# A change to a kernel

A Trainium2 kernel in raw Bass. Each change is traced through the code before it is run; then its result is given, and at the end why.

## The inputs

From the reference program:

~~~python
kernel_name = 'mk_macaron_d1_jaxref_r8_5de910'
_drawn_inputs = setup_inputs
def setup_inputs(seed: int=0):
    np.random.seed(seed)
    _w = jnp.asarray
    def _L0_attn_setup():
        import jax, jax.numpy as jnp
        import numpy as np
        BATCH, SEQ, D_MODEL, STATE_DIM = (8, 256, 128, 128)
        def _cayley_circulant_eigenvalues(a_params, n):
            half_n = n // 2
            a_full = jnp.zeros((n,), dtype=a_params.dtype)
            a_full = a_full.at[1:half_n].set(a_params[:half_n - 1])
            a_full = a_full.at[half_n + 1:].set(-a_params[:half_n - 1][::-1])
            omega = jnp.fft.fft(a_full).imag
            w2 = omega * omega
            denom = 1.0 + w2
            return ((1.0 - w2) / denom + 1j * (-2.0 * omega / denom)).astype(jnp.complex64)
        key = jax.random.key(seed)
        k1, k2, k3, k4 = jax.random.split(key, 4)
        u = jax.random.normal(k1, (BATCH, SEQ, D_MODEL), dtype=jnp.float32)
        a_params = jax.random.normal(k2, (STATE_DIM // 2,), dtype=jnp.float32) * 0.1
        B_w = jax.random.normal(k3, (STATE_DIM, D_MODEL), dtype=jnp.float32) / np.sqrt(D_MODEL).astype(np.float32)
        C_w = jax.random.normal(k4, (D_MODEL, STATE_DIM), dtype=jnp.float32) / np.sqrt(STATE_DIM).astype(np.float32)
        D = jnp.zeros((D_MODEL,), dtype=jnp.float32)
        return {'u': u, 'a_params': a_params, 'B_w': B_w, 'C_w': C_w, 'D': D}
    _L0_attn_in = _L0_attn_setup()
    def _L0_ffn_setup():
        import jax, jax.numpy as jnp
        import numpy as np
        B, S, D = (4, 256, 128)
        E = 8
        F = 512
        T = B * S
        CAP = 160
        key = jax.random.key(seed)
        k1, k2, k3, k4 = jax.random.split(key, 4)
        inputs = jax.random.normal(k1, (B, S, D), dtype=jnp.float32)
        gate_w = jax.random.normal(k2, (D, E), dtype=jnp.float32) / np.sqrt(D)
        w1 = jax.random.normal(k3, (E, D, F), dtype=jnp.float32) / np.sqrt(D)
        w2 = jax.random.normal(k4, (E, F, D), dtype=jnp.float32) / np.sqrt(F)
        return {'inputs': inputs, 'gate_w': gate_w, 'w1': w1, 'w2': w2}
    _L0_ffn_in = _L0_ffn_setup()
    _d = {'L0_attn_u': _L0_attn_in['u'], 'L0_attn_a_params': _L0_attn_in['a_params'], 'L0_attn_B_w': _L0_attn_in['B_w'], 'L0_attn_C_w': _L0_attn_in['C_w'], 'L0_attn_D': _L0_attn_in['D'], 'L0_ffn_gate_w': _L0_ffn_in['gate_w'], 'L0_ffn_w1': _L0_ffn_in['w1'], 'L0_ffn_w2': _L0_ffn_in['w2']}
    _x0 = _d['L0_attn_u']
    _d['L0_attn_u'] = jax.random.normal(jax.random.fold_in(jax.random.key(seed), 1), (8, 512, 128), dtype=_x0.dtype)
    del _x0
    return _d
def setup_inputs(seed=0):
    import zlib
    import numpy as np
    out = dict(_drawn_inputs(seed))
    spreads = {'L0_attn_D': (0.0, 0.8)}
    factors = {}
    for name, (base, spread) in spreads.items():
        noise = np.random.default_rng([zlib.crc32(name.encode()), seed]).standard_normal(out[name].shape)
        drawn = base * np.exp(spread * noise) if base else spread * noise
        out[name] = jnp.asarray(drawn.astype(out[name].dtype))
    for name, factor in factors.items():
        out[name] = (out[name] * factor).astype(out[name].dtype)
    return out
~~~

## The kernel

This version passes the check below. Parts that the changes do not touch are left out, as marked.

~~~python
import concourse.bass as bass
from concourse import mybir
from contextlib import ExitStack
def macaron_moe_ssm_kernel(nc, x_in, x_turned, a_params, b_w, c_w_turned, d_skip, gate_w, w1, w2,
                           const_center, const_early, const_late, out):
    F32, F16, BF16, I16, I32, U32 = (mybir.dt.float32, mybir.dt.float16, mybir.dt.bfloat16, mybir.dt.int16,
                                     mybir.dt.int32, mybir.dt.uint32)
    ALU, ACT, AX = mybir.AluOpType, mybir.ActivationFunctionType, mybir.AxisListType.X
    NB, SEQ, D = x_in.shape
    E, _, F = w1.shape
    P = 128
    T = NB * SEQ
    TB = SEQ // P
    NT = T // P
    CAP = 160
    SLOTS = E * CAP
    NS = SLOTS // P
    FC = F // P
    HC = FC // 2
    Q = 32
    SW = 64
    NSTRIP = SLOTS // SW
    PIECES = [[(0, NB)], [(0, 2), (2, 6), (6, NB)]]
    TURNED = [(0, 4), (4, NB - 1)]
    HALF = NT // 2
    ROUTE_FROM = PIECES[1][0][1] + 1
    SKIP = 2.0 * T
    EPS = 1e-5
    ctx = ExitStack()
    with ctx:
        def sb(name, shape, dt=F32):
            return ctx.enter_context(nc.sbuf_tensor(name, shape, dt))
        def sem(name):
            return ctx.enter_context(nc.semaphore(name))
        bank = [ctx.enter_context(nc.psum_tensor(f"bank{i}", [P, 512], F32)) for i in range(8)]
# ... lines 36 to 39 left out
        def part(n):
            at[0] += n
            return ce[:, at[0] - n:at[0]]
# ... lines 43 to 54 left out
        eps = sb("eps", [P, 1])
# ... lines 56 to 59 left out
        gate = sb("gate", [P, E])
# ... lines 61 to 64 left out
        x1 = sb("x1", [P, NT, D])
        x2 = sb("x2", [P, NT, D])
# ... lines 67 to 92 left out
        xcT = sb("xcT", [P, SLOTS])
        gstat = sb("gstat", [P, NS, 6])
        gmv = sb("gmv", [P, NS, 2])
        gsd = sb("gsd", [P, NS])
        table_load = sb("table_load", [P, 2])
        grs = sb("grs", [P, NS])
        lg = sb("lg", [P, NS, E])
        lgx = sb("lgx", [P, NS])
        pe_ = sb("prob_e", [P, NS, E])
        psm = sb("prob_sum", [P, NS])
        prc = sb("prob_rc", [P, NS])
        gscale = sb("gscale", [P, NS])
# ... lines 105 to 112 left out
        g1 = sb("g1", [P, D + E])
# ... lines 114 to 131 left out
        x1_dram = nc.dram_tensor("x1_scratch", [T, D], F32, kind="Internal").ap()
        x_rows = x_in.rearrange("b s d -> (b s) d")
        out_rows = out.rearrange("b s d -> (b s) d")
        def tiles(rows, b):
            return rows[b * SEQ:(b + 1) * SEQ, :].rearrange("(c p) d -> p c d", p=P)
        warm_set, eps_set, place_set, d_center = sem("warm_set"), sem("eps_set"), sem("place_set"), sem("d_center")
        d_early, d_late, d_gate, d_par, d_bw, d_cw, d_dsk = (sem(f"d_{n}") for n in
                                                             ("early", "late", "gate", "par", "bw", "cw", "dsk"))
        d_w1 = [sem(f"d_w1_{i}") for i in range(2)]
        d_w2 = [sem(f"d_w2_{i}") for i in range(2)]
# ... lines 142 to 152 left out
        def piece(n, k):
            return n * len(PIECES[0]) + k
        PITCH = D + E
        def last_y(c):
            b, at_ = (bank[4], c * PITCH) if c < TB - 1 else (bank[5], 0)
            return b[:, at_:at_ + PITCH]
        def hot_parts(n, k):
            t0, t1 = (b * TB for b in PIECES[n][k])
            return [(t0, (t0 + t1) // 2), ((t0 + t1) // 2, t1)] if n == 0 else [(t0, t1)]
        def parts_before(n, k):
            return sum(len(hot_parts(m, j)) for m in range(2) for j in range(len(PIECES[m])) if (m, j) < (n, k))
        marked, ranked, rank_read, hot, placed, indexed = (sem(n) for n in ("marked", "ranked", "rank_read", "hot",
                                                                            "placed", "indexed"))
        centered, slotT_ps, slotT_sb, slot_logits = (sem(n) for n in ("centered", "slotT_ps", "slotT_sb", "slot_logits"))
        gsd_r, lg_r, pe_r = (sem(n) for n in ("gsd_r", "lg_r", "pe_r"))
        h_ps, h_sb, eo_ps, eo_sb, row_ps, row_sb = (sem(n) for n in ("h_ps", "h_sb", "eo_ps", "eo_sb", "row_ps",
                                                                     "row_sb"))
        svar, ssd_r, snb_r, u_r, ud_r, w_r = (sem(n) for n in ("svar", "ssd_r", "snb_r", "u_r", "ud_r", "w_r"))
        wT_ps, wT_sb = sem("wT_ps"), sem("wT_sb")
        uT_ps, uT_sb, v_ps, vq_sb, va_r, vb_r, z_r = (sem(n) for n in ("uT_ps", "uT_sb", "v_ps", "vq_sb", "va_r",
                                                                       "vb_r", "z_r"))
        zc_r, zs_r, y_ps, x2_r = (sem(n) for n in ("zc_r", "zs_r", "y_ps", "x2_r"))
        def experts_before(j):
            return -(-(j + 1) * P // CAP)
        def tiles_before(e):
            return -(-(e + 1) * CAP // P)
        def steps(text):
            return [(word[0], int(word[1])) for word in text.split()]
        pe_steps = steps("i0 x1 i1 x2 u0 i2 d0 i3 u1 i4 l0 l1 u2 i5 d1 i6 i7 l2 l3 l4 l5 u3 i8 i9 d2 l6 l7 l8 l9 "
                         "u4 o0 o1 d3 u5 o2 o3 d4 o4 u6 o5 d5 u7 o6 d6 o7 d7 o8 o9")
        dve_steps = steps("i0 i1 i2 i3 i4 d0 i5 i6 i7 i8 d1 i9 d2 l0 f0 o0 o1 d3 p7 "
                          "o2 o3 d4 p8 o4 o5 d5 o6 d6 o7 d7 o8 o9")
        act_steps = steps("i0 i1 u0 i2 i3 u1 i4 u2 i5 i6 i7 u3 i8 i9 g0 e0 u4 u5 u6 u7")
        block = ctx.enter_context(nc.Block())
        @block.sync
        def _(sp):
            sp.dma_start(center[:, :], const_center).then_inc(d_center, 16)
            for b in range(NB):
                sp.dma_start(xt[:, b * SEQ:(b + 1) * SEQ], x_turned[:, b * SEQ:(b + 1) * SEQ]).then_inc(d_xt[b], 16)
            sp.dma_start(bw[:, :], b_w).then_inc(d_bw, 16)
            sp.dma_start(cwT[:, :], c_w_turned).then_inc(d_cw, 16)
            sp.dma_start(cl[:, :], const_late).then_inc(d_late, 16)
            for i in range(2):
                h = slice(i * E // 2, (i + 1) * E // 2)
                sp.dma_start(w1s[:, h, :], w1[h].rearrange("e d f -> d e f")).then_inc(d_w1[i], 16)
                for e in range(i * E // 2, (i + 1) * E // 2):
                    sp.dma_start(w2s[:, e, :, :], w2[e].rearrange("(c p) d -> p c d", p=P)).then_inc(d_w2[i], 16)
            sp.dma_start(dsk[:, :], d_skip.partition_broadcast(P)).then_inc(d_dsk, 16)
            sp.wait_ge(d_gather[NS - 1], 16)
            sp.dma_start(x1_dram, x_rows).then_inc(d_fill, 16)
            sp.wait_ge(d_fill, 16)
            sp.wait_ge(d_scatter, 16 * NS)
            for b in range(NB):
                sp.dma_start(x1[:, b * TB:(b + 1) * TB, :], tiles(x1_dram, b)).then_inc(d_x1[b], 16)
            for b in range(NB):
                sp.wait_ge(x2_r, b + 1)
                sp.dma_start(tiles(out_rows, b), x2[:, b * TB:(b + 1) * TB, :]).then_inc(d_out, 16)
            sp.wait_ge(d_out, 16 * NB)
            sp.wait_ge(d_scatter, 16 * NS * 2)
        @block.gpsimd
        def _(pool):
            links = [0]
            def link(ins):
                links[0] += 1
                ins.then_inc(pool_chain, 1)
                pool.wait_ge(pool_chain, links[0])
            nc.gpsimd.memset(eps[:, :], EPS).then_inc(eps_set, 1)
            for n in range(2):
                for mask in restart[n]:
# ... lines 222 to 225 left out
            nc.gpsimd.tensor_copy(tri_bf[:, :], tri_less_one).then_inc(pool_set, 1)
            nc.gpsimd.tensor_copy(strip_no[:, :, :], iota_strip.unsqueeze(2).broadcast_to([P, NSTRIP, NT]))
            nc.gpsimd.tensor_copy(token_half[:, :], token_code).then_inc(pool_set, 1)
            nc.gpsimd.memset(xg[:, :, :], 0.0).then_inc(pool_set, 1)
            def gather(n):
                pool.wait_ge(indexed, n + 1)
                pool.wait_ge(pool_set, 3)
                if n == 1:
                    pool.wait_ge(d_out, 16 * NB)
                    pool.wait_ge(row_sb, NS)
                for j in range(NS):
                    pool.indirect_dma_start(xg[:, j, :], None, (x_rows, out_rows)[n],
                                            bass.IndirectOffsetOnAxis(ap=tok[:, j:j + 1], axis=0),
                                            bounds_check=T - 1, oob_is_err=False).then_inc(d_gather[j], 16)
            def scatter(n):
                if n == 0:
                    pool.wait_ge(d_fill, 16)
                for j in range(NS):
                    pool.wait_ge(row_sb, n * NS + j + 1)
                    pool.indirect_dma_start((x1_dram, out_rows)[n],
                                            bass.IndirectOffsetOnAxis(ap=tok[:, j:j + 1], axis=0),
                                            xnew[:, j, :], None,
                                            bounds_check=T - 1, oob_is_err=False).then_inc(d_scatter, 16)
# ... lines 249 to 252 left out
            def skip_product(b):
                pool.wait_ge(u_r, b + 1)
                if b >= 1:
                    pool.wait_ge(w_r, b)
                nc.gpsimd.tensor_tensor(ud[:, :, :], u[:, b % 2, :, :],
                                        dsk[:, :].unsqueeze(1).broadcast_to([P, TB, D]), ALU.mult).then_inc(ud_r, 1)
            def skip_sum(b):
                pool.wait_ge(ud_r, b + 1)
                if b >= 2:
                    pool.wait_ge(x2_r, b - 1)
                nc.gpsimd.tensor_tensor(w[:, b % 2, :, :], ud[:, :, :], x1[:, b * TB:(b + 1) * TB, :],
                                        ALU.add).then_inc(w_r, 1)
            def turn_back(b):
                pool.wait_ge(vq_sb, b + 1)
                if b >= 1:
                    pool.wait_ge(z_r, b)
                nc.gpsimd.tensor_tensor(vb[:, :], vq[:, :], st[:, 0:SEQ], ALU.mult).then_inc(vb_r, 1)
            def turn_forth(b):
                pool.wait_ge(z_r, b + 1)
                if b >= 2:
                    pool.wait_ge(y_ps, b - 1)
                nc.gpsimd.tensor_tensor(zs[:, b % 2, :], z[:, :], st[:, 0:SEQ], ALU.mult).then_inc(zs_r, 1)
            for i in range(-1, NB):
                if i >= 0:
# ... lines 277 to 286 left out
        def _(act):
            act.dma_start(gate[:, :], gate_w).then_inc(d_gate, 16)
            act.dma_start(ce[:, :], const_early).then_inc(d_early, 16)
            act.dma_start(par[:, :], a_params.rearrange("(n o) -> n o", o=1)).then_inc(d_par, 16)
            act.wait_ge(eps_set, 1)
            nc.scalar.activation(table_load[:, 0:1], eps[:, 0:1], ACT.Sqrt)
            act.wait_ge(d_early, 16)
            nc.scalar.copy(place_no[:, :, :], iota_place.unsqueeze(2).broadcast_to([P, SW, NT])).then_inc(place_set, 1)
            for k, (b0, b1) in enumerate(TURNED):
                rows = (b1 - b0) * Q
                act.wait_ge(lgT_ps, k + 1)
                nc.scalar.copy(lgT[0:rows, k, :], bank[2 + k][0:rows, :]).then_inc(lgT_sb, 1)
            act.wait_ge(set_ps, 1)
            nc.scalar.copy(g1[:, 0:D], bank[4][:, 0:P])
            nc.scalar.copy(g2[:, 0:D], bank[4][:, P:2 * P])
            nc.scalar.copy(bt[:, :], bank[6][:, 0:2 * P]).then_inc(tables, 1)
            act.wait_ge(set_ps, 2)
            nc.scalar.copy(gT[:, :], bank[4][:, 0:2 * P]).then_inc(tables, 1)
            act.wait_ge(set_ps, 3)
            nc.scalar.copy(g1[:, D:D + E], bank[4][:, 0:E])
            nc.scalar.copy(g2[:, D:D + E], bank[4][:, E:2 * E]).then_inc(tables, 1)
            def copy_xT(b):
                act.wait_ge(xT_ps, b + 1)
                if b >= 2:
                    act.wait_ge(logits, len(TURNED) + 1 + b - 1)
                nc.scalar.copy(xT[:, b % 2, :], bank[1][:, :]).then_inc(xT_sb, 1)
            def slots(n):
                def slot_in(j):
                    act.wait_ge(slotT_ps, n * NS + j + 1)
                    nc.scalar.copy(xcT[:, j * P:(j + 1) * P],
                                   bank[j % 2][:, 0:P]).then_inc(slotT_sb, 1)
                def relu(e):
                    for half in range(2):
                        act.wait_ge(h_ps, n * 2 * E + 2 * e + half + 1)
                        if e >= 2:
                            act.wait_ge(eo_ps, n * E + e - 1)
                        nc.scalar.activation(hT[:, e % 2, half * HC:(half + 1) * HC, :],
                                             bank[4 + half][:, 0:HC * CAP]
                                             .rearrange("p (c s) -> p c s", c=HC), ACT.Relu).then_inc(h_sb, 1)
                for kind, i in act_steps:
                    if kind == "i":
                        slot_in(i)
                    elif kind == "g":
                        act.wait_ge(centered, n * NS + NS)
                        nc.scalar.activation(gsd[:, :], gmv[:, :, 1], ACT.Sqrt, bias=eps[:, 0:1]).then_inc(gsd_r, 1)
                        nc.scalar.activation(table_load[:, 1:2], eps[:, 0:1], ACT.Exp)
                    elif kind == "e":
                        act.wait_ge(lg_r, n + 1)
                        nc.scalar.activation(pe_[:, :, :], lg[:, :, :], ACT.Exp).then_inc(pe_r, 1)
                    else:
                        relu(i)
            slots(0)
            def deviation(b):
                act.wait_ge(svar, b + 1)
                if b >= 2:
                    act.wait_ge(snb_r, b - 1)
                nc.scalar.activation(ssd[:, b % 2, :], smv[:, b % 2, :, 1], ACT.Sqrt, bias=eps[:, 0:1]).then_inc(ssd_r, 1)
            def normalise(b):
                act.wait_ge(snb_r, b + 1)
                if b >= 2:
                    act.wait_ge(ud_r, b - 1)
                    act.wait_ge(uT_ps, b - 1)
                for c in range(TB):
                    ins = nc.scalar.activation(u[:, b % 2, c, :], x1[:, b * TB + c, :], ACT.Identity,
                                               bias=snb[:, b % 2, c:c + 1], scale=srs[:, b % 2, c:c + 1])
                ins.then_inc(u_r, 1)
            for i in range(-2, NB + 2):
                if 0 <= i < NB:
                    act.wait_ge(v_ps, i + 1)
                    if i >= 1:
                        act.wait_ge(vb_r, i)
                    nc.scalar.copy(vq[:, :], bank[5][:, :]).then_inc(vq_sb, 1)
                if i + 2 < NB:
                    deviation(i + 2)
                if 0 <= i + 1 < NB:
                    act.wait_ge(uT_ps, i + 2)
                    if i >= 1:
                        act.wait_ge(v_ps, i)
                    nc.scalar.copy(uT[:, (i + 1) % 2, :], bank[0][:, :]).then_inc(uT_sb, 1)
                if i + 2 < NB:
                    normalise(i + 2)
                if i == NB - 1:
                    act.wait_ge(wT_ps, 1)
                    act.wait_ge(v_ps, NB - 1)
                    nc.scalar.copy(uT[:, NB % 2, :], bank[0][:, :]).then_inc(wT_sb, 1)
                if 0 <= i - 1 < NB - 1:
# ... lines 373 to 375 left out
        def _(dve):
            links = [0]
            def link(ins):
                links[0] += 1
                ins.then_inc(dve_chain, 1)
                dve.wait_ge(dve_chain, links[0])
            V = nc.vector
# ... lines 383 to 387 left out
            def eigenvalues():
                dve.wait_ge(omega_ps, 1)
                link(V.tensor_copy(om[:, 0:1], bank[5][:, E:E + 1]))
                link(V.tensor_tensor(om[:, 1:2], om[:, 0:1], om[:, 0:1], ALU.mult))
                link(V.tensor_scalar(om[:, 2:3], om[:, 1:2], 1.0, None, ALU.add))
                link(V.reciprocal(om[:, 3:4], om[:, 2:3]))
                link(V.tensor_scalar(om[:, 2:3], om[:, 1:2], -1.0, 1.0, ALU.mult, ALU.add))
                V.memset(ct[:, 0:1], 1.0)
                V.memset(st[:, 0:1], 0.0)
                V.tensor_tensor(ct[:, 1:2], om[:, 2:3], om[:, 3:4], ALU.mult)
                link(V.scalar_tensor_tensor(st[:, 1:2], om[:, 0:1], -2.0, om[:, 3:4], ALU.mult, ALU.mult))
            def powers(first, last):
                for level in range(first, last):
                    m = 1 << level
                    V.tensor_scalar(tmp[:, 0, 0:m], st[:, 1:m + 1], st[:, m:m + 1], None, ALU.mult)
                    link(V.tensor_scalar(tmp[:, 1, 0:m], ct[:, 1:m + 1], st[:, m:m + 1], None, ALU.mult))
                    V.scalar_tensor_tensor(ct[:, m + 1:2 * m + 1], ct[:, 1:m + 1], ct[:, m:m + 1], tmp[:, 0, 0:m],
                                           ALU.mult, ALU.subtract)
                    link(V.scalar_tensor_tensor(st[:, m + 1:2 * m + 1], st[:, 1:m + 1], ct[:, m:m + 1],
                                                tmp[:, 1, 0:m], ALU.mult, ALU.add))
            def rate(logits_in, t0, wd):
                ts = slice(t0, t0 + wd)
                def by_batch(a):
                    return a.rearrange("p (b c) e -> p b c e", c=TB)
                link(V.reduce_max(top[:, ts].rearrange("p (b c) -> p b c", c=TB), logits_in, axis=AX))
                return V.tensor_tensor(by_batch(is_top[:, ts, :]), logits_in,
                                       by_batch(top[:, ts].unsqueeze(2).broadcast_to([P, wd, E])), ALU.is_equal)
            def choose(n, k, t0, wd):
                first = PIECES[n][k][0] * TB
                ts = slice(t0, t0 + wd)
                link(V.tensor_tensor(key[:, ts, :], is_top[:, ts, :],
                                     rev_bf[:, :].unsqueeze(1).broadcast_to([P, wd, E]), ALU.mult))
                link(V.reduce_max(top_key[:, ts], key[:, ts, :], axis=AX))
                return V.tensor_tensor(chosen[n][k][:, :, t0 - first:t0 - first + wd].rearrange("p e t -> p t e"),
                                       key[:, ts, :], top_key[:, ts].unsqueeze(2).broadcast_to([P, wd, E]), ALU.is_equal)
            def plain(a, wd):
                return a[:, 0:wd * E].rearrange("p (b c e) -> p b c e", c=TB, e=E)
            def mark(n, k, parts=(True, True)):
                b0, b1 = PIECES[n][k]
                if n == 0:
# ... lines 428 to 440 left out
                else:
                    wd = (b1 - b0) * TB
                    dve.wait_ge(logits, len(TURNED) + 1 + b1)
                    if parts[0]:
                        link(rate(plain(bank[2 + k % 2], wd), b0 * TB, wd))
                    if not parts[1]:
                        return
                    link(choose(n, k, b0 * TB, wd))
                count_up(n, k)
            def count_up(n, k):
                V.tensor_tensor_scan(counted[n][k][:, :, :].rearrange("p e t -> p (e t)"),
                                     restart[n][k][:, :, :].rearrange("p e t -> p (e t)"),
                                     chosen[n][k][:, :, :].rearrange("p e t -> p (e t)"), 0.0,
                                     ALU.mult, ALU.add).then_inc(marked, 1)
            def make_hot(n, k, parts=(True, True)):
                b0, b1 = PIECES[n][k]
                wd = (b1 - b0) * TB
                ts = slice(b0 * TB, b1 * TB)
                if parts[0]:
                    dve.wait_ge(ranked, piece(n, k) + 1)
                    if n == 0:
                        dve.wait_ge(pool_set, 2)
                        dve.wait_ge(place_set, 1)
                    rank = bank[2 + k % 2][:, 0:wd * E].rearrange("p (e t) -> p e t", e=E)
                    V.tensor_tensor(own_count[:, :, ts], rank, chosen[n][k][:, :, :], ALU.mult).then_inc(rank_read, 1)
                    dve.wait_ge(rank_read, piece(n, k) + 1)
                    link(V.reduce_sum(count[:, ts], own_count[:, :, ts].rearrange("p e t -> p t e"), axis=AX))
                    V.tensor_scalar(over[:, ts], count[:, ts], CAP + 0.5, SKIP, ALU.is_gt, ALU.mult)
                    link(V.scalar_tensor_tensor(slot_f[:, ts], top_key[:, ts], -float(CAP), count[:, ts],
                                                ALU.mult, ALU.add))
                    link(V.scalar_tensor_tensor(slot_i[:, ts], slot_f[:, ts], float(SLOTS - 1), over[:, ts],
                                                ALU.add, ALU.add))
# ... lines 473 to 475 left out
                if not parts[1]:
                    return
                link(V.tensor_tensor(hot_strip[:, :, ts], split_i[:, 1, ts].unsqueeze(1).broadcast_to([P, NSTRIP, wd]),
                                     strip_no[:, :, ts], ALU.is_equal))
                V.tensor_tensor(hot_tok[:, :, ts], hot_strip[:, :, ts],
                                token_half[:, ts].unsqueeze(1).broadcast_to([P, NSTRIP, wd]), ALU.mult)
                for t0, t1 in hot_parts(n, k):
                    V.tensor_tensor(hot_place[:, :, t0:t1],
                                    split_i[:, 0, t0:t1].unsqueeze(1).broadcast_to([P, SW, t1 - t0]),
                                    place_no[:, :, t0:t1], ALU.is_equal).then_inc(hot, 1)
            def index(n):
                code = bank[7][0:SW, 0:NSTRIP]
                dve.wait_ge(placed, n + 1)
                V.tensor_scalar(unfilled[:, :], code, 0.0, SKIP / (HALF * P), ALU.is_equal, ALU.mult)
                link(V.tensor_scalar(below[:, :], code, -1.0, -1.0, ALU.mult, ALU.add))
                V.scalar_tensor_tensor(tok_low[:, :], code, -1.0, below[:, :], ALU.add, ALU.max)
                link(V.scalar_tensor_tensor(tok_high[:, :], code, 0.0, unfilled[:, :], ALU.is_lt, ALU.add))
                if n == 1:
                    dve.wait_ge(d_scatter, 16 * NS)
                for r in range(P // SW):
                    ins = V.scalar_tensor_tensor(tok[r * SW:(r + 1) * SW, :], tok_high[:, r::P // SW], float(HALF * P),
                                                 tok_low[:, r::P // SW], ALU.mult, ALU.add)
                ins.then_inc(indexed, 1)
            def slots(n):
                def slot_in(j):
                    dve.wait_ge(d_gather[j], 16 * (n + 1))
                    link(V.bn_stats(gstat[:, j, :], xg[:, j, :]))
                    link(V.bn_aggr(gmv[:, j, :], gstat[:, j, :]))
                    ins = V.tensor_scalar(xc[:, j, :], xg[:, j, :], gmv[:, j, 0:1], None, ALU.subtract)
                    ins.then_inc(centered, 1)
                def half_prob():
                    dve.wait_ge(gsd_r, n + 1)
                    link(V.reciprocal(grs[:, :], gsd[:, :]))
                    dve.wait_ge(slot_logits, n + 1)
                    link(V.tensor_tensor(lg[:, :, :], bank[2][:, 0:NS * E].rearrange("p (t e) -> p t e", e=E),
                                         grs[:, :].unsqueeze(2).broadcast_to([P, NS, E]), ALU.mult))
                    link(V.reduce_max(lgx[:, :], lg[:, :, :], axis=AX))
                    V.tensor_tensor(lg[:, :, :], lg[:, :, :], lgx[:, :].unsqueeze(2).broadcast_to([P, NS, E]),
                                    ALU.subtract).then_inc(lg_r, 1)
                def half_prob_end():
                    dve.wait_ge(pe_r, n + 1)
                    link(V.reduce_sum(psm[:, :], pe_[:, :, :], axis=AX))
                    link(V.reciprocal(prc[:, :], psm[:, :]))
                    link(V.scalar_tensor_tensor(gscale[:, :], grs[:, :], 0.5, prc[:, :], ALU.mult, ALU.mult))
                for kind, i in dve_steps:
                    if kind == "i":
                        slot_in(i)
                    elif kind == "l":
                        half_prob()
                    elif kind == "d":
                        dve.wait_ge(eo_ps, n * E + i + 1)
                        V.tensor_copy(eoT[:, i * CAP:(i + 1) * CAP], bank[6 + i % 2][:, 0:CAP]).then_inc(eo_sb, 1)
                    elif kind == "f":
                        half_prob_end()
                    elif kind == "p":
                        if n == 0:
                            powers(i, i + 1)
                    else:
                        dve.wait_ge(row_ps, n * NS + i + 1)
                        V.scalar_tensor_tensor(xnew[:, i, :], bank[2 + i % 2][:, 0:P],
                                               gscale[:, i:i + 1], xg[:, i, :], ALU.mult, ALU.add).then_inc(row_sb, 1)
            eigenvalues()
            dve.wait_ge(pool_set, 1)
            for k in range(len(PIECES[0])):
                mark(0, k)
                powers(1, 2)
                make_hot(0, k)
            powers(2, 3)
            index(0)
            powers(3, 7)
            slots(0)
            def stats(b):
                dve.wait_ge(d_x1[b], 16)
                for c in range(TB):
                    ins = V.bn_stats(sstat[:, b % 2, c, :], x1[:, b * TB + c, :])
                link(ins)
                if b >= 2:
                    dve.wait_ge(ssd_r, b - 1)
                for c in range(TB):
                    ins = V.bn_aggr(smv[:, b % 2, c, :], sstat[:, b % 2, c, :])
                ins.then_inc(svar, 1)
            def shift(b):
                dve.wait_ge(svar, b + 1)
                dve.wait_ge(ssd_r, b + 1)
                if b >= 2:
                    dve.wait_ge(u_r, b - 1)
                link(V.reciprocal(srs[:, b % 2, :], ssd[:, b % 2, :]))
                V.scalar_tensor_tensor(snb[:, b % 2, :], smv[:, b % 2, :, 0], -1.0, srs[:, b % 2, :],
                                       ALU.mult, ALU.mult).then_inc(snb_r, 1)
            def add_back(b):
                dve.wait_ge(y_ps, b + 1)
                dve.wait_ge(w_r, b + 1)
                V.tensor_tensor(x2[:, b * TB:(b + 1) * TB, :], bank[6][:, :].rearrange("p (c d) -> p c d", c=TB),
                                w[:, b % 2, :, :], ALU.add).then_inc(x2_r, 1)
            def finish_last():
                y3 = bank[4][:, 0:(TB - 1) * PITCH].rearrange("p (c d) -> p c d", c=TB - 1)
                t0 = (NB - 1) * TB
                V.tensor_tensor(x2[:, t0:t0 + TB - 1, :], y3[:, :, 0:D], w[:, (NB - 1) % 2, 0:TB - 1, :], ALU.add)
                V.tensor_tensor(x2[:, t0 + TB - 1, :], bank[5][:, 0:D], w[:, (NB - 1) % 2, TB - 1, :],
                                ALU.add).then_inc(x2_r, 1)
            def mark_last():
                b0, b1 = PIECES[1][-1]
                wd = (b1 - b0 - 1) * TB
                in_bank = plain(bank[2], wd + TB)
                dve.wait_ge(logits, len(TURNED) + 1 + NB)
                rate(in_bank[:, 0:b1 - b0 - 1], b0 * TB, wd)
                link(V.tensor_copy(last_logits[:, :, :], bank[2][:, wd * E:(wd + TB) * E]
                                   .rearrange("p (c e) -> p c e", c=TB)))
                dve.wait_ge(y_ps, NB)
# ... lines 585 to 593 left out
            for i in range(-2, NB):
                if i + 2 < NB:
                    stats(i + 2)
                if 0 <= i < NB:
                    dve.wait_ge(v_ps, i + 1)
                    V.tensor_tensor(va[:, :], bank[4][:, :], ct[:, 0:SEQ], ALU.mult).then_inc(va_r, 1)
                if i == NB - 1:
                    mark(1, 1)
# ... lines 602 to 605 left out
                if 0 <= i < NB:
# ... lines 607 to 612 left out
                    if i >= 2:
                        dve.wait_ge(y_ps, i - 1)
                    V.tensor_tensor(zc[:, i % 2, :], z[:, :], ct[:, 0:SEQ], ALU.mult).then_inc(zc_r, 1)
                if i == ROUTE_FROM:
                    mark(1, 0, (True, False))
# ... lines 618 to 630 left out
        def _(pe):
            M = nc.tensor.matmul
            def keep_warm(n, to=4):
                for _ in range(n):
                    M(bank[to][:, :], ones_bf[:, :], warm_in[:, :], start=True, stop=True)
# ... lines 636 to 638 left out
            pe.wait_ge(d_gate, 16)
            M(bank[5][:, 0:E], center[:, :], gate[:, :], start=True, stop=True).then_inc(gate_ps, 1)
            keep_warm(2)
            pe.wait_ge(gate_sb, 1)
            def omega():
                pe.wait_ge(d_early, 16)
                pe.wait_ge(d_par, 16)
                M(bank[5][:, E:E + 1], sines[0:P // 2, :], par[:, :], start=True, stop=True).then_inc(omega_ps, 1)
            def turn_x2(b):
                pe.wait_ge(x2_r, b + 1)
                if b >= 1:
                    pe.wait_ge(xT_sb, b)
                for c in range(TB):
                    ins = nc.tensor.transpose(bank[1][:, c * P:(c + 1) * P], x2[:, b * TB + c, :], ident)
                ins.then_inc(xT_ps, 1)
            def gate_turned(k):
                for j, b in enumerate(range(*TURNED[k])):
                    pe.wait_ge(d_xt[b], 16)
                    ins = M(bank[2 + k][j * Q:(j + 1) * Q, :], gate_c[:, :], xt[:, b * SEQ:(b + 1) * SEQ],
                            start=True, stop=True)
                    if b + 1 < TURNED[k][1]:
                        keep_warm(2)
                ins.then_inc(lgT_ps, 1)
            def turn_logits(k):
                rows = (TURNED[k][1] - TURNED[k][0]) * Q
                pe.wait_ge(lgT_sb, k + 1)
                for c in range(TB):
                    ins = nc.tensor.transpose(bank[2 + k][:, c * rows:(c + 1) * rows],
                                              lgT[0:rows, k, c * P:(c + 1) * P], ident[0:rows, 0:rows])
                ins.then_inc(logits, 1)
            def gate_last():
                pe.wait_ge(d_xt[NB - 1], 16)
                for c in range(TB):
                    t = (NB - 1) * TB + c
                    ins = M(bank[1][:, c * E:(c + 1) * E], xt[:, t * P:(t + 1) * P], gate_c[:, 0:E],
                            start=True, stop=True)
                ins.then_inc(logits, 1)
            def gate_x2(b):
                k = [b0 <= b < b1 for b0, b1 in PIECES[1]].index(True)
                pe.wait_ge(xT_sb, b + 1)
                if k >= 2 and b == PIECES[1][k][0]:
                    pe.wait_ge(rank_read, piece(1, k - 2) + 1)
                for c in range(TB):
                    t = (b - PIECES[1][k][0]) * TB + c
                    ins = M(bank[2 + k % 2][:, t * E:(t + 1) * E], xT[:, b % 2, c * P:(c + 1) * P], gate_c[:, 0:E],
                            start=True, stop=True)
                ins.then_inc(logits, 1)
            def rank(n, k):
                wd = (PIECES[n][k][1] - PIECES[n][k][0]) * TB
                pe.wait_ge(marked, piece(n, k) + 1)
                q = bank[2 + k % 2][:, 0:wd * E].rearrange("p (e t) -> p e t", e=E)
                for before in range(k):
                    last = (PIECES[n][before][1] - PIECES[n][before][0]) * TB - 1
                    M(q, ones_bf[:, :], counted[n][before][:, :, last:last + 1].broadcast_to([P, E, wd]),
                      start=(before == 0), stop=False)
                M(q, ones_bf[:, :], counted[n][k][:, :, :], start=(k == 0), stop=False)
                M(q, tri_bf[:, :], chosen[n][k][:, :, :], start=False, stop=True).then_inc(ranked, 1)
            def place(n, k):
                for part_no, (t0, t1) in enumerate(hot_parts(n, k)):
                    pe.wait_ge(hot, parts_before(n, k) + part_no + 1)
                    for t in range(t0, t1):
                        ins = M(bank[7][0:SW, 0:NSTRIP], hot_place[:, :, t], hot_tok[:, :, t],
                                start=(t == 0), stop=(t == NT - 1))
                if k == len(PIECES[n]) - 1:
                    ins.then_inc(placed, 1)
            def slots(n):
                for kind, i in pe_steps:
                    if kind == "x":
                        keep_warm(i)
                    elif kind == "i":
                        pe.wait_ge(centered, n * NS + i + 1)
                        if i >= 2:
                            pe.wait_ge(slotT_sb, n * NS + i - 1)
                        nc.tensor.transpose(bank[i % 2][:, 0:P], xc[:, i, :], ident)\
                            .then_inc(slotT_ps, 1)
                    elif kind == "l":
                        pe.wait_ge(slotT_sb, n * NS + i + 1)
                        pe.wait_ge(indexed, n + 1)
                        ins = M(bank[2][:, i * E:(i + 1) * E], xcT[:, i * P:(i + 1) * P], gate[:, :],
                                start=True, stop=True)
                        if i == NS - 1:
                            ins.then_inc(slot_logits, 1)
                    elif kind == "u":
                        if n == 0 and i % (E // 2) == 0:
                            pe.wait_ge(d_w1[i // (E // 2)], 16)
                        pe.wait_ge(slotT_sb, n * NS + tiles_before(i))
                        for half in range(2):
                            if i >= 1:
                                pe.wait_ge(h_sb, n * 2 * E + 2 * (i - 1) + half + 1)
                            for c in range(HC):
                                ch = half * HC + c
                                ins = M(bank[4 + half][:, c * CAP:(c + 1) * CAP],
                                        w1s[:, i, ch * P:(ch + 1) * P], xcT[:, i * CAP:(i + 1) * CAP],
                                        start=True, stop=True)
                            ins.then_inc(h_ps, 1)
                    elif kind == "d":
                        if n == 0 and i % (E // 2) == 0:
                            pe.wait_ge(d_w2[i // (E // 2)], 16 * (E // 2))
                        pe.wait_ge(h_sb, n * 2 * E + 2 * i + 2)
                        if i >= 2:
                            pe.wait_ge(eo_sb, n * E + i - 1)
                        for c in range(FC):
                            ins = M(bank[6 + i % 2][:, 0:CAP], w2s[:, i, c, :], hT[:, i % 2, c, :],
                                    start=(c == 0), stop=(c == FC - 1))
                        ins.then_inc(eo_ps, 1)
                    else:
                        pe.wait_ge(eo_sb, n * E + min(E, experts_before(i)))
                        if i == 0:
                            pe.wait_ge(lg_r, n + 1)
                        if i >= 2:
                            pe.wait_ge(row_sb, n * NS + i - 1)
                        nc.tensor.transpose(bank[2 + i % 2][:, 0:P], eoT[:, i * P:(i + 1) * P], ident)\
                            .then_inc(row_ps, 1)
            gate_turned(0)
            omega()
            keep_warm(2)
            turn_logits(0)
            gate_turned(1)
            keep_warm(2)
            turn_logits(1)
            gate_last()
            pe.wait_ge(d_late, 16)
            pe.wait_ge(d_bw, 16)
            pe.wait_ge(d_cw, 16)
            M(bank[6][:, 0:2 * P], bw[:, :], basis_in, start=True, stop=True)
            M(bank[4][:, 0:P], basis_out, cwT[:, :], start=True, stop=True)
            M(bank[4][:, P:2 * P], basis_turned, cwT[:, :], start=True, stop=True).then_inc(set_ps, 1)
            pe.wait_ge(pool_set, 1)
            rank(0, 0)
            pe.wait_ge(tables, 1)
            nc.tensor.transpose(bank[4][:, 0:P], g1[:, 0:D], ident)
            nc.tensor.transpose(bank[4][:, P:2 * P], g2[:, 0:D], ident).then_inc(set_ps, 1)
            keep_warm(3, 5)
            pe.wait_ge(tables, 2)
            M(bank[4][:, 0:E], gT[:, 0:P], gate_c[:, 0:E], start=True, stop=True)
            M(bank[4][:, E:2 * E], gT[:, P:2 * P], gate_c[:, 0:E], start=True, stop=True).then_inc(set_ps, 1)
            keep_warm(10, 5)
            place(0, 0)
# ... lines 777 to 779 left out
            def turn_u(b):
                pe.wait_ge(u_r, b + 1)
                if b >= 1:
                    pe.wait_ge(uT_sb, b)
                for c in range(TB):
                    ins = nc.tensor.transpose(bank[0][:, c * P:(c + 1) * P], u[:, b % 2, c, :], ident)
                ins.then_inc(uT_ps, 1)
            def read_out(b):
                pe.wait_ge(zc_r, b + 1)
                pe.wait_ge(zs_r, b + 1)
                if b >= 1:
                    pe.wait_ge(x2_r, b)
                for c in range(TB):
                    cs = slice(c * P, (c + 1) * P)
                    M(bank[6][:, cs], zc[:, b % 2, cs], g1[:, 0:D], start=True, stop=False)
                    ins = M(bank[6][:, cs], zs[:, b % 2, cs], g2[:, 0:D], start=False, stop=True)
                ins.then_inc(y_ps, 1)
            pe.wait_ge(row_sb, NS)
            keep_warm(27)
            pe.wait_ge(d_x1[0], 16)
# ... lines 800 to 802 left out
            def turn_w():
                pe.wait_ge(w_r, NB)
                pe.wait_ge(uT_sb, NB)
                for c in range(TB):
                    ins = nc.tensor.transpose(bank[0][:, c * P:(c + 1) * P], w[:, (NB - 1) % 2, c, :], ident)
                ins.then_inc(wT_ps, 1)
            def gate_w():
                pe.wait_ge(wT_sb, 1)
                pe.wait_ge(rank_read, piece(1, 0) + 1)
                for c in range(TB):
                    t = (NB - 1 - PIECES[1][-1][0]) * TB + c
                    ins = M(bank[2][:, t * E:(t + 1) * E], uT[:, NB % 2, c * P:(c + 1) * P], gate_c[:, 0:E],
                            start=True, stop=True)
                ins.then_inc(logits, 1)
            def read_out_last():
                pe.wait_ge(zc_r, NB)
                pe.wait_ge(zs_r, NB)
                pe.wait_ge(va_r, NB)
                pe.wait_ge(vq_sb, NB)
                for c in range(TB):
                    cs = slice(c * P, (c + 1) * P)
                    y = last_y(c)
                    M(y, zc[:, (NB - 1) % 2, cs], g1[:, :], start=True, stop=False)
                    ins = M(y, zs[:, (NB - 1) % 2, cs], g2[:, :], start=False, stop=True)
                ins.then_inc(y_ps, 1)
            for i in range(NB):
# ... lines 829 to 832 left out
                M(bank[4][:, :], bt[:, 0:P], uT[:, i % 2, :], start=True, stop=True)
                M(bank[5][:, :], bt[:, P:2 * P], uT[:, i % 2, :], start=True, stop=True).then_inc(v_ps, 1)
                if i == NB - 1:
                    gate_x2(i - 2)
# ... lines 837 to 862 left out
def shape_constants(np, P, E, SW, NSTRIP, NT):
# ... lines 864 to 871 left out
    early = np.concatenate([
        eye, sines,
        (n[:, None] <= n[None, :]).astype(float) - 1.0,
        np.tile(E - np.arange(E), (P, 1)), np.tile(np.arange(SW), (P, 1)), np.tile(np.arange(NSTRIP), (P, 1)),
        token_code], axis=1)
# ... lines 877 to 886 left out
def kernel(**inputs):
# ... lines 888 to 890 left out
    ins = {n: np.ascontiguousarray(inputs[n]) for n in (
        "L0_attn_u", "L0_attn_a_params", "L0_attn_B_w", "L0_attn_C_w", "L0_attn_D", "L0_ffn_gate_w", "L0_ffn_w1", "L0_ffn_w2")}
# ... lines 893 to 901 left out
    args = [nc.dram_tensor(n, a.shape, mybir.dt.from_np(a.dtype), kind="ExternalInput").ap()
            for n, a in arrays.items()]
    out = nc.dram_tensor("out", shape, mybir.dt.float32, kind="ExternalOutput").ap()
# ... lines 905 to 908 left out
~~~

## The check

Each version is built for the chip and then run in the instruction-level simulator with its race detector on. The run must end, and the outputs must be finite and agree with the reference within bounds. A version can fail by a data race, a semaphore race, a deadlock, NaN or inf, wrong values, a read of memory that it has not written, or a refusal by the build. The simulator fills memory that was never written with NaN and refuses most reads of bytes that still belong to an earlier tile.

## Change 1, to the kernel above

~~~diff
--- before.py
+++ after.py
@@ -178,11 +178,12 @@
             return -(-(e + 1) * CAP // P)
         def steps(text):
             return [(word[0], int(word[1])) for word in text.split()]
-        pe_steps = steps("i0 x1 i1 x2 u0 i2 d0 i3 u1 i4 l0 l1 u2 i5 d1 i6 i7 l2 l3 l4 l5 u3 i8 i9 d2 l6 l7 l8 l9 "
-                         "u4 o0 o1 d3 u5 o2 o3 d4 o4 u6 o5 d5 u7 o6 d6 o7 d7 o8 o9")
-        dve_steps = steps("i0 i1 i2 i3 i4 d0 i5 i6 i7 i8 d1 i9 d2 l0 f0 o0 o1 d3 p7 "
-                          "o2 o3 d4 p8 o4 o5 d5 o6 d6 o7 d7 o8 o9")
-        act_steps = steps("i0 i1 u0 i2 i3 u1 i4 u2 i5 i6 i7 u3 i8 i9 g0 e0 u4 u5 u6 u7")
+        pe_steps = steps("i0 x1 i1 x2 u0 i2 d0 i3 u1 l0 l1 i4 d1 l2 l3 l4 u2 i5 i6 d2 u3 o0 i7 o1 d3 i8 o2 u4 i9 o3 "
+                         "d4 l5 l6 l7 l8 l9 u5 o4 d5 u6 o5 d6 u7 o6 d7 o7 o8 o9")
+        dve_steps = steps("i0 i1 i2 i3 i4 d0 l0 i5 f0 d1 i6 d2 i7 o0 o1 i8 d3 o2 i9 o3 d4 l1 f1 o4 p7 d5 o5 "
+                          "p8 d6 o6 d7 o7 o8 o9")
+        act_steps = steps("i0 i1 u0 i2 i3 u1 i4 g0 u2 e0 i5 i6 u3 i7 i8 i9 u4 g1 e1 u5 u6 u7")
+        SOFT = [(0, 5), (5, NS)]
         block = ctx.enter_context(nc.Block())
         @block.sync
         def _(sp):
@@ -327,12 +328,15 @@
                     if kind == "i":
                         slot_in(i)
                     elif kind == "g":
-                        act.wait_ge(centered, n * NS + NS)
-                        nc.scalar.activation(gsd[:, :], gmv[:, :, 1], ACT.Sqrt, bias=eps[:, 0:1]).then_inc(gsd_r, 1)
+                        j0, j1 = SOFT[i]
+                        act.wait_ge(centered, n * NS + j1)
+                        nc.scalar.activation(gsd[:, j0:j1], gmv[:, j0:j1, 1], ACT.Sqrt, bias=eps[:, 0:1])\
+                            .then_inc(gsd_r, 1)
                         nc.scalar.activation(table_load[:, 1:2], eps[:, 0:1], ACT.Exp)
                     elif kind == "e":
-                        act.wait_ge(lg_r, n + 1)
-                        nc.scalar.activation(pe_[:, :, :], lg[:, :, :], ACT.Exp).then_inc(pe_r, 1)
+                        j0, j1 = SOFT[i]
+                        act.wait_ge(lg_r, 2 * n + i + 1)
+                        nc.scalar.activation(pe_[:, j0:j1, :], lg[:, j0:j1, :], ACT.Exp).then_inc(pe_r, 1)
                     else:
                         relu(i)
             slots(0)
@@ -503,30 +507,34 @@
                     link(V.bn_aggr(gmv[:, j, :], gstat[:, j, :]))
                     ins = V.tensor_scalar(xc[:, j, :], xg[:, j, :], gmv[:, j, 0:1], None, ALU.subtract)
                     ins.then_inc(centered, 1)
-                def half_prob():
-                    dve.wait_ge(gsd_r, n + 1)
-                    link(V.reciprocal(grs[:, :], gsd[:, :]))
-                    dve.wait_ge(slot_logits, n + 1)
-                    link(V.tensor_tensor(lg[:, :, :], bank[2][:, 0:NS * E].rearrange("p (t e) -> p t e", e=E),
-                                         grs[:, :].unsqueeze(2).broadcast_to([P, NS, E]), ALU.mult))
-                    link(V.reduce_max(lgx[:, :], lg[:, :, :], axis=AX))
-                    V.tensor_tensor(lg[:, :, :], lg[:, :, :], lgx[:, :].unsqueeze(2).broadcast_to([P, NS, E]),
+                def half_prob(h):
+                    j0, j1 = SOFT[h]
+                    js, wd = slice(j0, j1), j1 - j0
+                    dve.wait_ge(gsd_r, 2 * n + h + 1)
+                    link(V.reciprocal(grs[:, js], gsd[:, js]))
+                    dve.wait_ge(slot_logits, 2 * n + h + 1)
+                    link(V.tensor_tensor(lg[:, js, :],
+                                         bank[2 + h][:, 0:wd * E].rearrange("p (t e) -> p t e", e=E),
+                                         grs[:, js].unsqueeze(2).broadcast_to([P, wd, E]), ALU.mult))
+                    link(V.reduce_max(lgx[:, js], lg[:, js, :], axis=AX))
+                    V.tensor_tensor(lg[:, js, :], lg[:, js, :], lgx[:, js].unsqueeze(2).broadcast_to([P, wd, E]),
                                     ALU.subtract).then_inc(lg_r, 1)
-                def half_prob_end():
-                    dve.wait_ge(pe_r, n + 1)
-                    link(V.reduce_sum(psm[:, :], pe_[:, :, :], axis=AX))
-                    link(V.reciprocal(prc[:, :], psm[:, :]))
-                    link(V.scalar_tensor_tensor(gscale[:, :], grs[:, :], 0.5, prc[:, :], ALU.mult, ALU.mult))
+                def half_prob_end(h):
+                    js = slice(*SOFT[h])
+                    dve.wait_ge(pe_r, 2 * n + h + 1)
+                    link(V.reduce_sum(psm[:, js], pe_[:, js, :], axis=AX))
+                    link(V.reciprocal(prc[:, js], psm[:, js]))
+                    link(V.scalar_tensor_tensor(gscale[:, js], grs[:, js], 0.5, prc[:, js], ALU.mult, ALU.mult))
                 for kind, i in dve_steps:
                     if kind == "i":
                         slot_in(i)
                     elif kind == "l":
-                        half_prob()
+                        half_prob(i)
                     elif kind == "d":
                         dve.wait_ge(eo_ps, n * E + i + 1)
                         V.tensor_copy(eoT[:, i * CAP:(i + 1) * CAP], bank[6 + i % 2][:, 0:CAP]).then_inc(eo_sb, 1)
                     elif kind == "f":
-                        half_prob_end()
+                        half_prob_end(i)
                     elif kind == "p":
                         if n == 0:
                             powers(i, i + 1)
@@ -714,9 +722,12 @@
                     elif kind == "l":
                         pe.wait_ge(slotT_sb, n * NS + i + 1)
                         pe.wait_ge(indexed, n + 1)
-                        ins = M(bank[2][:, i * E:(i + 1) * E], xcT[:, i * P:(i + 1) * P], gate[:, :],
-                                start=True, stop=True)
-                        if i == NS - 1:
+                        h = int(i >= SOFT[1][0])
+                        if i == SOFT[1][0]:
+                            pe.wait_ge(row_sb, n * NS + 4)
+                        ins = M(bank[2 + h][:, (i - SOFT[h][0]) * E:(i - SOFT[h][0] + 1) * E],
+                                xcT[:, i * P:(i + 1) * P], gate[:, :], start=True, stop=True)
+                        if i + 1 in (SOFT[0][1], SOFT[1][1]):
                             ins.then_inc(slot_logits, 1)
                     elif kind == "u":
                         if n == 0 and i % (E // 2) == 0:
@@ -744,7 +755,9 @@
                     else:
                         pe.wait_ge(eo_sb, n * E + min(E, experts_before(i)))
                         if i == 0:
-                            pe.wait_ge(lg_r, n + 1)
+                            pe.wait_ge(lg_r, 2 * n + 1)
+                        if i == SOFT[1][0]:
+                            pe.wait_ge(lg_r, 2 * n + 2)
                         if i >= 2:
                             pe.wait_ge(row_sb, n * NS + i - 1)
                         nc.tensor.transpose(bank[2 + i % 2][:, 0:P], eoT[:, i * P:(i + 1) * P], ident)\
~~~

### Trace

1. The diff, in order.
   - Schedules: `pe_steps`, `dve_steps` and `act_steps` are reordered, and `SOFT = [(0, 5), (5, NS)]` is new, with NS = 10.
   - ACT `g` and `e` each run twice a round, on columns 0:5 then 5:10 of `gsd`, `gmv`, `lg` and `pe_`. `gsd_r`, `lg_r` and `pe_r` now rise by 2 a round.
   - DVE `half_prob(h)` and `half_prob_end(h)` work on slices of `grs`, `lg`, `lgx`, `psm`, `prc` and `gscale`. `half_prob(h)` reads PSUM `bank[2 + h]`.
   - PE `l` puts slots 0–4 in bank 2 and 5–9 in bank 3, with a new wait on `row_sb`. `slot_logits` rises after l4 and l9.
   - PE `o` waits for `lg_r` at o0 and at o5.

2. Does any string lose or repeat a step? PE has i0–i9, l0–l9, u0–u7, d0–d7 and o0–o9, each once. DVE has i0–i9, d0–d7, o0–o9, l0, l1, f0, f1, p7 and p8. ACT has i0–i9, u0–u7, g0, e0, g1 and e1. All are complete, and each kind stays in ascending order, as its counter needs.

3. Can the queues lock in the first half (n = 0)?
   - DVE i0–i4 takes `centered` to 5. PE i0, i1 feed ACT i0, i1. u0 needs `slotT_sb` ≥ ceil(160/128) = 2, which is met.
   - ACT u0 gives `h_sb` 2, so d0 runs. u1 needs `slotT_sb` 3 and `h_sb` 2.
   - l0 and l1 need `slotT_sb` 2. i4 needs `centered` 5 and `slotT_sb` 3. d1 needs `h_sb` 4, from ACT u1.
   - l4 needs `slotT_sb` 5. ACT i4 stands before g0, so l4 runs and `slot_logits` becomes 1.
   - DVE l0 needs `gsd_r` 1 (ACT g0, `centered` ≥ 5) and `slot_logits` 1. It gives `lg_r` 1.
   - PE u2 needs slot tile 4 and `h_sb` 4, and precedes PE i5. ACT u2 therefore runs, then e0 on `lg_r` 1. DVE i5 does not wait on e0, and f0 gets `pe_r` 1.

4. The middle trips.
   - DVE d1 and i6 run. PE i6 needs `centered` 7 and `slotT_sb` 5. PE d2 needs `h_sb` 6 and `eo_sb` 1.
   - DVE d2 precedes DVE i7, and PE d2 precedes PE i7, so no cycle forms. PE u3 needs tile 5.
   - o0 needs `eo_sb` 1 and `lg_r` 1. PE i7 needs `centered` 8 and `slotT_sb` 6, from ACT i5. o1 needs `eo_sb` 2.
   - d3 needs `h_sb` 8, from ACT u3, which stands before ACT i7. DVE o0, o1, i8 and d3 follow.
   - PE i8 needs `centered` 9. o2 needs `eo_sb` ceil(384/160) = 3 and `row_sb` 1. u4 needs tile 7, i8 being the ninth.
   - PE i9 needs `centered` 10. DVE i9 follows DVE o2, whose `row_ps` 3 comes from PE o2, before PE i9.
   - ACT u4 follows ACT i9. PE u4 and i9 both precede PE d4, which needs `h_sb` 10.
   - o3 needs `eo_sb` 4, which DVE d3 gives, and `row_sb` 2.

5. The last part.
   - l5 waits `row_sb` ≥ 4. DVE o3 stands before DVE d4 and needs only `row_ps` 4 from PE o3, already issued. l9 makes `slot_logits` 2.
   - ACT g1 follows u4, with `centered` 10 met, so DVE l1 gives `lg_r` 2. ACT e1 gives `pe_r` 2 and f1 passes.
   - PE o4 needs `eo_sb` 4. d5 needs ACT u5, which follows e1, and e1 does not depend on d5.
   - o5 needs `eo_sb` 5 (DVE d4) and `lg_r` 2. o6 needs `eo_sb` 6, from DVE d5; o7 needs 7, from d6; o8 and o9 need 8, from d7. On DVE each of those copies precedes the matching row.
   - PE d6 needs `eo_sb` 5, and d7 needs 6. Both are met. No cycle is found, and round 1 shifts every target by its per-round total.

6. Are all targets rescaled? `gsd_r` is waited at 1, 2, 3, 4 through `2 * n + h + 1`. `slot_logits` and `pe_r` follow the same form. `lg_r` is waited on ACT at `2 * n + i + 1` and on PE at `2 * n + 1` and `2 * n + 2`. Each has one incrementing engine. No old-form wait remains in the printed lines.

7. Does a logits bank collide with a row bank? The Trainium skill's PSUM page makes any two engines on one bank and quadrant an error.
   - l0–l4 write bank 2 after `indexed`, and `index` follows every ranking read of that round on DVE. o0 reuses bank 2 only after `lg_r`, whose last producer follows a linked PSUM read.
   - o1 writes bank 3 before any half-1 logits. l5 writes it after `row_sb` 4, so DVE has finished reading o1 and o3.
   - o5 overwrites bank 3 after `lg_r` 2, after the linked read in DVE l1. Meanwhile o4 uses bank 2, with `row_sb` ≥ 3 covering DVE o2.
   - Each logits matmul is a one-shot `start=True, stop=True` on separate columns, so clearing flags in the bank destroys no open sum.
   - Columns are `(i - SOFT[h][0]) * E`, 0 to 39, and DVE reads `0:wd * E` with wd = 5. These match.

8. Are sliced SBUF values ready and kept?
   - `gmv` 0:5 is linked before `centered` 5, and the ACT read of it precedes any rewrite, because DVE later waits `gsd_r`.
   - `gscale` 0:5 is written and linked in f0 before o0–o4. Columns 5:10 come from f1, which precedes o5.
   - `grs`, `lgx`, `psm` and `prc` are linked per slice. In round 1, `lg` 0:5 is rewritten after DVE waited `pe_r` 1, so ACT e0 has read it.
   - `table_load[:, 1:2]` is written by ACT alone and never read in the printed lines; between its writes in g0 and g1, PE u3 waits for `h_sb` from ACT u2, and ACT u3 waits for `h_ps` from PE u3.

9. Do the moved powers matter? p7 and p8 stay inside `slots(0)` on DVE, with their own links, before `stats` and every mixing step. `tmp` has no other printed user there. Closed.

10. Early rows raise another question: does scatter meet gather? Formerly o0 followed DVE i9, so all gathers had landed. Now `row_sb` can reach 1 after i7, before `d_gather[8]` and `d_gather[9]` are waited.
    - In round 0, `gather` reads `x_rows` and `scatter` writes `x1_dram`. SP additionally waits `d_gather[NS - 1]` before the fill, and scatter waits `d_fill`.
    - In round 1 both use `out_rows`, so scatter of tile 0 can run while gathers 8 and 9 are still reading. The Trainium skill's DMA page says nothing orders two DMAs on one queue.
    - Are the bytes the same? A token has one expert and one rank, hence at most one slot, and unfilled slots get an index beyond `bounds_check=T - 1`. Tiles 0 and 8 or 9 therefore name disjoint rows, and no value can be disturbed.
    - A detector that took every indirect access as the whole tensor could object. The ten scatters already write `out_rows` without waiting for one another's completion, so by that rule they would overlap as well. The caller lines 277–286 are left out. A doubt remains about detection only.
    - `xg` is not reused early: `gather(1)` waits `row_sb` NS, and o_j reads `xg[:, j]` after its own gather was waited in i_j.

11. Are the operands legal? All slices start at partition 0, and each DVE op has at most one PSUM tensor. ACT reads SBUF with an SBUF bias. Sqrt and Exp already alternate, and the skill's ScalarE page says the compiler back end places a load where needed. No buffer grows.

12. Weighing: no cycle, wrong target or shared-bank overlap was found. The riskiest new access is l5 into bank 3, closed by `pe.wait_ge(row_sb, n * NS + 4)`. The remaining doubt is scatter beside late gathers on `out_rows`, where at most one slot per token keeps the rows apart. The forecast is a pass.

Verdict before the run: it passes the check (chance of passing: 85 in 100).

### Result

The version passed the check. It also gave the right result on a Trainium2 chip.

## Why change 1 passed

A near version failed with a data race:

~~~text
PsumBankConflict: PSUM bank conflict (core 0): Activation READ(bank1) and the earlier PE WRITE(bank1) both use PSUM bank 1, partitions 0-31, and nothing orders them: the earlier instruction is PE instruction #142 and engine Activation is only synchronized with PE instructions through #136.
Prior Instruction I-1584 :  PE Matmult wait:S[indexed]>=1 out=[dt.float32@bank1_set+136:[[512, 128], [1, 8]]] in=[dt.float32@gate_set:[[8, 128], [1, 8]], dt.float32@xcT_set+128:[[1280, 128], [1, 128]]] start_tensor_calc=True stop_tensor_calc=True tile_size=(128, 128) tile_position=(0, 0) 
[cut]
~~~

From that version to this one (the hunks that bear on the fault; 2 others are left out):

~~~diff
--- before.py
+++ after.py
@@ -515,5 +515,5 @@
                     dve.wait_ge(slot_logits, 2 * n + h + 1)
                     link(V.tensor_tensor(lg[:, js, :],
-                                         bank[1][:, P + j0 * E:P + j1 * E].rearrange("p (t e) -> p t e", e=E),
+                                         bank[2 + h][:, 0:wd * E].rearrange("p (t e) -> p t e", e=E),
                                          grs[:, js].unsqueeze(2).broadcast_to([P, wd, E]), ALU.mult))
                     link(V.reduce_max(lgx[:, js], lg[:, js, :], axis=AX))
@@ -723,6 +723,9 @@
                         pe.wait_ge(slotT_sb, n * NS + i + 1)
                         pe.wait_ge(indexed, n + 1)
-                        ins = M(bank[1][:, P + i * E:P + (i + 1) * E], xcT[:, i * P:(i + 1) * P], gate[:, :],
-                                start=True, stop=True)
+                        h = int(i >= SOFT[1][0])
+                        if i == SOFT[1][0]:
+                            pe.wait_ge(row_sb, n * NS + 4)
+                        ins = M(bank[2 + h][:, (i - SOFT[h][0]) * E:(i - SOFT[h][0] + 1) * E],
+                                xcT[:, i * P:(i + 1) * P], gate[:, :], start=True, stop=True)
                         if i + 1 in (SOFT[0][1], SOFT[1][1]):
                             ins.then_inc(slot_logits, 1)
~~~

The easiest break was where the five-slot logits sit in PSUM while tile transposes and row transposes still run. The version keeps them in `bank[2 + h]`, which the slot tiles, `bank[j % 2]`, never use. The remaining sharing, with the row transposes, is ordered by `pe.wait_ge(row_sb, n * NS + 4)` before l5 and by the `lg_r` waits before o0 and o5.

The near version wrote `bank[1][:, P + i * E:P + (i + 1) * E]`. The message's write at `bank1_set+136` is 128 + 8, so it is l1. ScalarE's read is likely the copy of slot tile 3, `bank[j % 2][:, 0:P]`. That copy waits only for the transpose of i3. Four u1 matmuls, l0 and l1 follow it, and six instructions after #136 is #142. l1 itself waits `slotT_sb` ≥ 2, which does not cover tile 3's copy.

The columns differ, but the rule goes by bank and quadrant: the message applies it, and the Trainium skill's PSUM page says disjoint columns still collide. Moving the DVE read and the PE write to banks 2 and 3 removes the pair. The near version was not run on a chip as far as is shown.

The trace in hindsight. The forecast was right. Step 7 decided it: banks 2 and 3 are followed through l0, o0, l5 and o5, and the `indexed`, `row_sb` and `lg_r` waits close each reuse. It asks only about row banks; it does not say that ScalarE's slot copies stay on `bank[j % 2]`, the neighbour that broke the near version.

Recounted: `experts_before` gives 1, 2, 3, 4, 4, 5, 6, 7, 8, 8 for o0 to o9, and `tiles_before` gives 2, 3, 4, 5, 7 for u0 to u4, as used in steps 3 to 5.

The pass settles step 10's door on detection in the simulator: scatter beside late gathers raised no report. That step leaned on a left-out caller.

To carry over. When a change moves partial results into another PSUM bank, or starts them earlier, list every engine still reading or writing that bank and find the wait covering each pair. Different columns of one bank and quadrant do not separate a PE write from a ScalarE read.
